# Pacing of the token-row scatter on the Pool queue in the FFN layers

A Trainium2 kernel in raw Bass, reviewed for correctness before it was run.

## The reference

~~~python
import numpy as np
import jax
import jax.numpy as jnp
def _softmax(x, axis=-1):
    return jax.nn.softmax(x, axis=axis)
def _gelu(x):
    return jax.nn.gelu(x, approximate=True)
def _silu(x):
    return jax.nn.silu(x)
def _sigmoid(x):
    return jax.nn.sigmoid(x)
def _layernorm(x, axis=-1, eps=1e-05):
    m = jnp.mean(x, axis=axis, keepdims=True)
    v = jnp.var(x, axis=axis, keepdims=True)
    return (x - m) / jnp.sqrt(v + eps)
def _scatter_add(tgt, idx, src, axis=0):
    return tgt.at[idx].add(src)
def _segment_sum(src, seg, n):
    return jax.ops.segment_sum(src, seg, n)
kernel_name = 'mk_macaron_d1_jaxref_r4_05bff1'
def setup_inputs(seed: int=0):
    np.random.seed(seed)
    _w = jnp.asarray
    def _L0_attn_setup():
        import jax, jax.numpy as jnp
        import numpy as np
        B, T, D_MODEL = (2, 256, 256)
        H, DEPTH = (8, 5)
        DH = D_MODEL // H
        key = jax.random.key(seed)
        k_x, k_wp, k_bp, k_wv, k_wo = jax.random.split(key, 5)
        x = jax.random.normal(k_x, (B, T, D_MODEL), dtype=jnp.float32)
        Wp = jax.random.normal(k_wp, (D_MODEL, H * DEPTH), dtype=jnp.float32) * 0.02
        bp = jnp.zeros((H * DEPTH,), dtype=jnp.float32)
        Wv = jax.random.normal(k_wv, (D_MODEL, D_MODEL), dtype=jnp.float32) * 0.02
        Wo = jax.random.normal(k_wo, (D_MODEL, D_MODEL), dtype=jnp.float32) * 0.02
        return {'x': x, 'Wp': Wp, 'bp': bp, 'Wv': Wv, 'Wo': Wo}
    _L0_attn_in = _L0_attn_setup()
    def _L0_ffn_setup():
        import math
        import jax, jax.numpy as jnp
        import numpy as np
        HIDDEN = 256
        INTER = 1024
        EXPERTS = 8
        B, T = (4, 512)
        EPS = 1e-12
        CAP_FACTOR = 1.0
        MIN_CAP = 4
        def layer_norm(x, g, b, eps=EPS):
            m = jnp.mean(x, axis=-1, keepdims=True)
            v = jnp.var(x, axis=-1, keepdims=True)
            return (x - m) * jax.lax.rsqrt(v + eps) * g + b
        def top1_gate(x, wg, capacity):
            logits = x @ wg
            gates = jax.nn.softmax(logits, axis=-1)
            E = wg.shape[-1]
            idx = jnp.argmax(gates, axis=-1)
            mask1 = jax.nn.one_hot(idx, E, dtype=gates.dtype)
            locations = jnp.cumsum(mask1, axis=0) - mask1
            mask1 = mask1 * (locations < capacity).astype(gates.dtype)
            gates1_s = jnp.sum(gates * mask1, axis=-1)
            loc_s = jnp.sum(locations * mask1, axis=-1).astype(jnp.int32)
            loc_oh = jax.nn.one_hot(loc_s, capacity, dtype=gates.dtype)
            combine = gates1_s[:, None, None] * mask1[:, :, None] * loc_oh[:, None, :]
            dispatch = jax.lax.stop_gradient((combine > 0).astype(x.dtype))
            return (combine, dispatch)
        key = jax.random.key(seed)
        ks = jax.random.split(key, 8)
        s = 0.02
        return {'x': jax.random.normal(ks[0], (B, T, HIDDEN), jnp.float32), 'attn_nw': jnp.ones((HIDDEN,), jnp.float32), 'attn_nb': jnp.zeros((HIDDEN,), jnp.float32), 'wg': jax.random.normal(ks[1], (HIDDEN, EXPERTS), jnp.float32) * s, 'inter_w': jax.random.normal(ks[2], (EXPERTS, HIDDEN, INTER), jnp.float32) * s, 'inter_b': jnp.zeros((EXPERTS, INTER), jnp.float32), 'output_w': jax.random.normal(ks[3], (EXPERTS, INTER, HIDDEN), jnp.float32) * s, 'output_b': jnp.zeros((EXPERTS, HIDDEN), jnp.float32), 'res_inter_w': jax.random.normal(ks[4], (HIDDEN, INTER), jnp.float32) * s, 'res_inter_b': jnp.zeros((INTER,), jnp.float32), 'res_output_w': jax.random.normal(ks[5], (INTER, HIDDEN), jnp.float32) * s, 'res_output_b': jnp.zeros((HIDDEN,), jnp.float32), 'res_coef': jax.random.normal(ks[6], (HIDDEN, 2), jnp.float32) * s}
    _L0_ffn_in = _L0_ffn_setup()
    _d = {'L0_attn_x': _L0_attn_in['x'], 'L0_attn_Wp': _L0_attn_in['Wp'], 'L0_attn_bp': _L0_attn_in['bp'], 'L0_attn_Wv': _L0_attn_in['Wv'], 'L0_attn_Wo': _L0_attn_in['Wo'], 'L0_ffn_attn_nw': _L0_ffn_in['attn_nw'], 'L0_ffn_attn_nb': _L0_ffn_in['attn_nb'], 'L0_ffn_wg': _L0_ffn_in['wg'], 'L0_ffn_inter_w': _L0_ffn_in['inter_w'], 'L0_ffn_inter_b': _L0_ffn_in['inter_b'], 'L0_ffn_output_w': _L0_ffn_in['output_w'], 'L0_ffn_output_b': _L0_ffn_in['output_b'], 'L0_ffn_res_inter_w': _L0_ffn_in['res_inter_w'], 'L0_ffn_res_inter_b': _L0_ffn_in['res_inter_b'], 'L0_ffn_res_output_w': _L0_ffn_in['res_output_w'], 'L0_ffn_res_output_b': _L0_ffn_in['res_output_b'], 'L0_ffn_res_coef': _L0_ffn_in['res_coef']}
    _x0 = _d['L0_attn_x']
    _d['L0_attn_x'] = jax.random.normal(jax.random.fold_in(jax.random.key(seed), 1), (2, 2048, 256), dtype=_x0.dtype)
    del _x0
    return _d
def reference(L0_attn_x, L0_attn_Wp, L0_attn_bp, L0_attn_Wv, L0_attn_Wo, L0_ffn_attn_nw, L0_ffn_attn_nb, L0_ffn_wg, L0_ffn_inter_w, L0_ffn_inter_b, L0_ffn_output_w, L0_ffn_output_b, L0_ffn_res_inter_w, L0_ffn_res_inter_b, L0_ffn_res_output_w, L0_ffn_res_output_b, L0_ffn_res_coef):
    def _L0_attn_ref(x, Wp, bp, Wv, Wo):
        import jax, jax.numpy as jnp
        import numpy as np
        B, T, D_MODEL = (2, 256, 256)
        H, DEPTH = (8, 5)
        DH = D_MODEL // H
        Bx, Tx, d = x.shape
        paths = jax.nn.sigmoid(x @ Wp + bp)
        paths = paths.reshape(Bx, Tx, H, DEPTH).transpose(0, 2, 1, 3)
        pq = paths[:, :, :, None, :]
        pk = paths[:, :, None, :, :]
        agree = pq * pk + (1.0 - pq) * (1.0 - pk)
        sim = jnp.cumprod(agree, axis=-1).sum(axis=-1) / DEPTH
        mask = jnp.triu(jnp.ones((Tx, Tx), dtype=bool), k=1)
        sim = jnp.where(mask[None, None], -jnp.inf, sim)
        attn = jax.nn.softmax(sim, axis=-1)
        V = (x @ Wv).reshape(Bx, Tx, H, DH).transpose(0, 2, 1, 3)
        ctx = jnp.einsum('bhqk,bhkd->bhqd', attn, V)
        ctx = ctx.transpose(0, 2, 1, 3).reshape(Bx, Tx, d)
        return ctx @ Wo
    def _L0_ffn_ref(x, attn_nw, attn_nb, wg, inter_w, inter_b, output_w, output_b, res_inter_w, res_inter_b, res_output_w, res_output_b, res_coef):
        import math
        import jax, jax.numpy as jnp
        import numpy as np
        HIDDEN = 256
        INTER = 1024
        EXPERTS = 8
        B, T = (4, 512)
        EPS = 1e-12
        CAP_FACTOR = 1.0
        MIN_CAP = 4
        def layer_norm(x, g, b, eps=EPS):
            m = jnp.mean(x, axis=-1, keepdims=True)
            v = jnp.var(x, axis=-1, keepdims=True)
            return (x - m) * jax.lax.rsqrt(v + eps) * g + b
        def top1_gate(x, wg, capacity):
            logits = x @ wg
            gates = jax.nn.softmax(logits, axis=-1)
            E = wg.shape[-1]
            idx = jnp.argmax(gates, axis=-1)
            mask1 = jax.nn.one_hot(idx, E, dtype=gates.dtype)
            locations = jnp.cumsum(mask1, axis=0) - mask1
            mask1 = mask1 * (locations < capacity).astype(gates.dtype)
            gates1_s = jnp.sum(gates * mask1, axis=-1)
            loc_s = jnp.sum(locations * mask1, axis=-1).astype(jnp.int32)
            loc_oh = jax.nn.one_hot(loc_s, capacity, dtype=gates.dtype)
            combine = gates1_s[:, None, None] * mask1[:, :, None] * loc_oh[:, None, :]
            dispatch = jax.lax.stop_gradient((combine > 0).astype(x.dtype))
            return (combine, dispatch)
        Bx, Tx, M = x.shape
        S = Bx * Tx
        E = wg.shape[-1]
        capacity = max(MIN_CAP, math.ceil(S / E * CAP_FACTOR))
        residual = x.reshape(S, M)
        attn_out = layer_norm(residual, attn_nw, attn_nb)
        combine, dispatch = top1_gate(attn_out, wg, capacity)
        dispatched = jnp.einsum('sec,sm->ecm', dispatch, attn_out)
        h = jax.nn.gelu(jnp.einsum('ecm,emi->eci', dispatched, inter_w) + inter_b[:, None, :], approximate=True)
        expert_out = jnp.einsum('eci,eim->ecm', h, output_w) + output_b[:, None, :]
        moe_out = jnp.einsum('sec,ecm->sm', combine, expert_out)
        rh = jax.nn.gelu(attn_out @ res_inter_w + res_inter_b, approximate=True)
        res_mlp_out = rh @ res_output_w + res_output_b
        coef = jax.nn.softmax(attn_out @ res_coef, axis=-1)
        out = res_mlp_out * coef[:, :1] + moe_out * coef[:, 1:]
        out = out + residual
        return out.reshape(Bx, Tx, M)
    x = L0_attn_x
    x = x + 0.5 * _L0_ffn_ref(_layernorm(x, axis=-1), L0_ffn_attn_nw, L0_ffn_attn_nb, L0_ffn_wg, L0_ffn_inter_w, L0_ffn_inter_b, L0_ffn_output_w, L0_ffn_output_b, L0_ffn_res_inter_w, L0_ffn_res_inter_b, L0_ffn_res_output_w, L0_ffn_res_output_b, L0_ffn_res_coef)
    x = x + _L0_attn_ref(_layernorm(x, axis=-1), L0_attn_Wp, L0_attn_bp, L0_attn_Wv, L0_attn_Wo)
    x = x + 0.5 * _L0_ffn_ref(_layernorm(x, axis=-1), L0_ffn_attn_nw, L0_ffn_attn_nb, L0_ffn_wg, L0_ffn_inter_w, L0_ffn_inter_b, L0_ffn_output_w, L0_ffn_output_b, L0_ffn_res_inter_w, L0_ffn_res_inter_b, L0_ffn_res_output_w, L0_ffn_res_output_b, L0_ffn_res_coef)
    return x
_drawn_inputs = setup_inputs
def setup_inputs(seed=0):
    import zlib
    import numpy as np
    out = dict(_drawn_inputs(seed))
    spreads = {'L0_attn_bp': (0.0, 0.8),
     'L0_ffn_attn_nw': (1.0, 0.6),
     'L0_ffn_attn_nb': (0.0, 0.8),
     'L0_ffn_inter_b': (0.0, 0.8),
     'L0_ffn_output_b': (0.0, 0.8),
     'L0_ffn_res_inter_b': (0.0, 0.769),
     'L0_ffn_res_output_b': (0.0, 0.283)}
    factors = {'L0_attn_Wp': 8.0,
     'L0_attn_Wv': 8.0,
     'L0_attn_Wo': 8.0,
     'L0_ffn_wg': 6.76,
     'L0_ffn_inter_w': 8.0,
     'L0_ffn_output_w': 8.0,
     'L0_ffn_res_coef': 5.495}
    for name, (base, spread) in spreads.items():
        noise = np.random.default_rng([zlib.crc32(name.encode()), seed]).standard_normal(out[name].shape)
        drawn = base * np.exp(spread * noise) if base else spread * noise
        out[name] = jnp.asarray(drawn.astype(out[name].dtype))
    for name, factor in factors.items():
        out[name] = (out[name] * factor).astype(out[name].dtype)
    return out
~~~

## The kernel before

This version passed the check below.

Parts that the change does not touch are left out, as marked.

~~~python
from contextlib import ExitStack
from collections import namedtuple
from math import sqrt
import concourse.bass as bass
from concourse import mybir
F32, F32R, F16, I32, U32 = (mybir.dt.float32, mybir.dt.float32r, mybir.dt.float16, mybir.dt.int32,
                            mybir.dt.uint32)
ALU = mybir.AluOpType
ACT = mybir.ActivationFunctionType
AX = mybir.AxisListType.X
P = 128
D = 256
KD = D // P
BATCH, SEQ = 2, 2048
TOKENS = BATCH * SEQ
NT = TOKENS // P
TT = 4
CH = TT * P
NC = TOKENS // CH
INTER = 1024
NK = INTER // P
NE = 8
CAP = TOKENS // NE
assert CAP == CH
NG = NE + 2
LN_EPS, FFN_EPS = 1e-5, 1e-12
H, DEPTH, DH = 8, 5, 32
NF = 2 ** DEPTH
ROW = D + 2
HG = 4
QC = SEQ // CH
MASKED = -30000.0
UP_BANKS = 2
H_RING, HS_RING = 2, 4
AHEAD = 2
EARLY = -1
LATE = (2, 1)
LAST = NC + NE - 1
# ... lines 39 to 43 left out
def macaron(nc, x, Wp, bp, Wv, Wo, nw, nb, wg, inter_w, inter_b, output_w, output_b,
            res_inter_w, res_inter_b, res_output_w, res_output_b, res_coef, out):
    x_tiles = x.rearrange("b (t p) d -> p (b t) d", p=P)
    slots_in = nc.dram_tensor("slots_in", [2 * TOKENS, ROW], F32).ap()
    moe_rows = nc.dram_tensor("moe_rows", [TOKENS + CAP, D], F32).ap()
    with ExitStack() as top:
        def sb(name, shape, dt=F32):
            return top.enter_context(nc.sbuf_tensor(name, shape, dt))
# ... lines 52 to 67 left out
        x_in = [top.enter_context(nc.semaphore(f"x_in{i}")) for i in range(3)]
        w1_in = top.enter_context(nc.semaphore("w1_in"))
# ... lines 70 to 114 left out
def constants(nc, mem, wg, res_coef, nw, nb, inter_b, res_inter_b, res_inter_w, x_tiles, x_in, w1_in):
    id32, id16, mask16, before16 = mem["id32"], mem["id16"], mem["mask16"], mem["before16"]
    NV = NE * NK + NK + 2 * KD
    with ExitStack() as ctx:
        rows = ctx.enter_context(nc.sbuf_tensor("vec_rows", [NV, P], F32))
        ids = ctx.enter_context(nc.sbuf_tensor("token_ids", [P, NT], I32))
        ranks = ctx.enter_context(nc.sbuf_tensor("rank_ids", [P, NE], I32))
        vec_ps = ctx.enter_context(nc.psum_tensor("vec_ps", [P, NV], F32))
        loaded = ctx.enter_context(nc.semaphore("c_loaded"))
        filled = ctx.enter_context(nc.semaphore("c_filled"))
        made = ctx.enter_context(nc.semaphore("c_made"))
        turned = ctx.enter_context(nc.semaphore("c_turned"))
# ... lines 127 to 175 left out
class Mlp:
    def __init__(self, nc, ctx, sems, tag):
        def sb(name, shape, dt=F32):
            return ctx.enter_context(nc.sbuf_tensor(f"{tag}_{name}", shape, dt))
        def sem(name):
            return sems.enter_context(nc.semaphore(f"{tag}_{name}"))
# ... lines 182 to 185 left out
        self.up_ps = [ctx.enter_context(nc.psum_tensor(f"{tag}_up{i}", [P, CH], F32)) for i in range(UP_BANKS)]
        self.down_ps = [ctx.enter_context(nc.psum_tensor(f"{tag}_down{i}", [P, CH], F32)) for i in range(TT)]
        self.side = [ctx.enter_context(nc.psum_tensor(f"{tag}_side{i}", [P, CH], F32)) for i in range(2)]
# ... lines 189 to 195 left out
    def split_x_hi(self, dve, c, source):
        if not (isinstance(c, int) and c == 0):
            dve.wait_ge(self.up_done, c * NK)
        self.nc.vector.tensor_copy(self.x_hi[:], source).then_inc(self.x_hid, 1)
# ... lines 200 to 202 left out
    def up(self, pe, c, k, w1_hi, w1_lo, first):
        nc = self.nc
        if not (first and k < UP_BANKS):
            pe.wait_ge(self.gelu_done, c * NK + (k - UP_BANKS + 1))
        bank = self.up_ps[k % UP_BANKS]
# ... lines 208 to 215 left out
    def gelu(self, act, c, k, bias, first):
        act.wait_ge(self.up_done, c * NK + (k + 1))
        if not (first and k < H_RING):
            act.wait_ge(self.h_split, c * NK + (k - H_RING + 1))
        if not (first and k < HS_RING):
            act.wait_ge(self.down_done, c * NK + (k - HS_RING + 1))
        for to in (self.h[:, k % H_RING, :], self.h_hi[:, k % HS_RING, :]):
            i = self.nc.scalar.activation(to, self.up_ps[k % UP_BANKS][:], ACT.Gelu_apprx_tanh, bias=bias)
        i.then_inc(self.gelu_done, 1)
    def split_h(self, dve, c, k, first):
        nc = self.nc
        dve.wait_ge(self.gelu_done, c * NK + (k + 1))
        if not (first and k < HS_RING):
            dve.wait_ge(self.down_done, c * NK + (k - HS_RING + 1))
        h, hi, lo = self.h[:, k % H_RING, :], self.h_hi[:, k % HS_RING, :], self.h_lo[:, k % HS_RING, :]
        nc.vector.tensor_tensor(lo, h, hi, ALU.subtract).then_inc(self.h_split, 1)
    def down(self, pe, c, k, w2_hi, w2_lo, first):
        nc = self.nc
        pe.wait_ge(self.h_split, c * NK + (k + 1))
        if k == 0 and not first:
            pe.wait_ge(self.evacuated, c)
        for t in range(TT):
# ... lines 238 to 244 left out
    def tensor_chunk(self, pe, c, weights, first=False, beside=None):
        for s in range(NK + AHEAD):
            if beside and s == UP_BANKS and EARLY in beside:
                beside[EARLY]()
            if s < NK:
                w1_hi, w1_lo, _, _ = weights(pe, s, True)
                self.up(pe, c, s, w1_hi, w1_lo, first)
            if s >= AHEAD:
                k = s - AHEAD
                _, _, w2_hi, w2_lo = weights(pe, k, False)
                self.down(pe, c, k, w2_hi, w2_lo, first)
                if beside and k in beside:
                    beside[k]()
def load_table(nc, mem, act, func):
    nc.scalar.activation(mem["act_idle"][:], mem["minus_half"][:, 0:1], func)
def split_sems(ctx, nc, tag, names):
    return {n: ctx.enter_context(nc.semaphore(f"{tag}_{n}")) for n in names.split()}
def wait_carried(nc, dve, scratch, sem, value):
    dve.wait_ge(sem, value)
    nc.vector.memset(scratch, 0.0)
W_RING, W_AHEAD = 8, 4
class ExpertFeed:
    WEIGHT_CHUNKS = NC // 2
    ROW_CHUNKS = NC // 2 + -(-TT * ROW // (KD * CH))
    def __init__(self, nc, aT_all, w_in, rows_in, inter_w, output_w, slots_in):
        n = self.WEIGHT_CHUNKS * CH
        assert n == KD * INTER == NK * D
        flat = aT_all[:].rearrange("p c k n -> p (c k n)")
        end = NC * KD * CH
        self.raw1 = flat[:, end - n:end].rearrange("p (h k n) -> p h k n", h=2, k=KD)
        self.raw2 = flat[:, end - 2 * n:end - n].rearrange("p (h k d) -> p h k d", h=2, d=D)
        self.rows = flat[:, end - 2 * n - TT * ROW:end - 2 * n].rearrange("p (t d) -> p t d", d=ROW)
        self.w_in, self.rows_in = w_in, rows_in
        self.w1_rows = inter_w.rearrange("e (k p) n -> e p k n", p=P)
        self.w2_rows = output_w.rearrange("e (k p) n -> e p k n", p=P)
        self.in_rows = slots_in.rearrange("(c t p) d -> c p t d", t=TT, p=P)
    def load_half(self, sp, e, half, sem, value):
        HALF = NK // 2
        sp.wait_ge(sem, value)
        sp.dma_start(self.raw1[:, half], self.w1_rows[e, :, :, half * HALF * P:(half + 1) * HALF * P]).then_inc(self.w_in[half], 16)
        sp.dma_start(self.raw2[:, half], self.w2_rows[e, :, half * HALF:(half + 1) * HALF, :]).then_inc(self.w_in[half], 16)
    def load_rows(self, sp, e, waits):
        for sem, value in waits:
            sp.wait_ge(sem, value)
        sp.dma_start(self.rows, self.in_rows[e]).then_inc(self.rows_in, 16)
def ffn_programs(nc, ctx, sems, mem, layer, x_tiles, x_in, res_w1, res_w2, res_b2, inter_w, output_w, output_b, slots_in,
                 moe_rows, out, w1_in):
    last_layer = layer == 1
    NORMED = layer
    first_late = NC - LATE[layer]
    to_rows = out if last_layer else moe_rows
    tag = f"f{layer}"
    x_all, wgc, vecT = mem["x_all"], mem["wgc"], mem["vecT"]
    def sb(name, shape, dt=F32):
        return ctx.enter_context(nc.sbuf_tensor(f"{tag}_{name}", shape, dt))
    m = Mlp(nc, ctx, sems, tag)
    w1 = [sb(f"w1_{n}", [P, KD, INTER], F32R) for n in ("hi", "lo")]
    w2 = [sb(f"w2_{n}", [P, NK, D], F32R) for n in ("hi", "lo")]
    part = sb("part", [P, TT, D])
    b2 = sb("b2", [P, D])
    c0, c1 = sb("c0", [P, NT]), sb("c1", [P, NT])
    idle = sb("idle", [P, 1])
    aT_all = sb("aT_all", [P, NC, KD, CH])
    flat = aT_all[:].rearrange("p c k n -> p (c k n)")
    raw1 = flat[:, 0:KD * INTER].rearrange("p (k n) -> p k n", k=KD)
    raw2 = flat[:, KD * INTER:KD * INTER + NK * D].rearrange("p (k n) -> p k n", k=NK)
    with nc.sbuf_tensor(f"{tag}_y_all", [P, NT, ROW], F32) as y_all:
        pass
    ew1 = [sb(f"ew1_{n}", [P, W_RING, KD, P], F32R) for n in ("hi", "lo")]
    ew2 = [sb(f"ew2_{n}", [P, W_RING, D], F32R) for n in ("hi", "lo")]
    sb("y_all_rest", [P, NT * ROW - 2 * W_RING * (KD * P + D)])
    aT = sb("aT", [P, KD, CH])
    zeros = sb("zeros", [P, ROW])
    stats = sb("stats", [P, TT, 6])
    mv, var, rstd, y = mem["mv"], mem["var"], mem["rstd"], mem["y"]
    lin = sb("lin", [P, 2, TT])
    logits = sb("logits", [P, NT, NG])
    logits_T = sb("logits_T", [P, P])
    dif, th = sb("dif", [P, TT]), sb("th", [P, TT])
    eb2 = sb("eb2", [P, 2, D])
    vacant, token, weight = (sb(n, [P, TT]) for n in ("vacant", "token", "weight"))
    weight_now = sb("weight_now", [P, TT])
    pool_idle = sb("pool_idle", [P, 1])
    to = sb("to", [P, TT], U32)
    top, eq = sb("top", [P, NT]), sb("eq", [P, NT, NE])
    lm, ex = sb("lm", [P, NT, NE]), sb("ex", [P, NT, NE])
    best, hot, hot16 = sb("best", [P, NT]), sb("hot", [P, NT, NE]), sb("hot16", [P, NT, NE], F16)
    incl, locs = sb("incl", [P, NE, NT]), sb("locs", [P, NE, NT])
    loc, keep, base = sb("loc", [P, NT]), sb("keep", [P, NT]), sb("base", [P, NT])
    t0, t1, rec = sb("t0", [P, NT]), sb("t1", [P, NT]), sb("rec", [P, NT])
    scatter_at = sb("scatter_at", [P, NT], U32)
    s = split_sems(sems, nc, tag, "stat_chain var_ready rstd_ready y_ready turned aT_all_ready lin_ready x_made "
                   "logits_done logits_read dif_ready th_ready updated gate lm_ready ex_ready hot_ready "
                   "counted placed scatter_ready scattered b2_in zeros_ready zeroed w_hid w_split rows_in e_turned "
                   "e_aT_ready e_hid e_split done_ready idled token_chain token_read to_ready stored "
                   + ("x_out last_in last_out" if last_layer else "moe_zeroed"))
    eb2_in = [sems.enter_context(nc.semaphore(f"{tag}_eb2_in{i}")) for i in range(2)]
    e_in = [sems.enter_context(nc.semaphore(f"{tag}_e_in{i}")) for i in range(2)]
    feed = ExpertFeed(nc, aT_all, e_in, s["rows_in"], inter_w, output_w, slots_in)
    cols = [slice(0, INTER // 2), slice(INTER // 2, INTER)]
    pieces = [([w[:, :, cols[0]] for w in w1], mem["w1_first"][:]), ([w[:] for w in w2], raw2),
              ([w[:, :, cols[1]] for w in w1], raw1[:, :, cols[1]])]
    w_in = [w1_in] + [sems.enter_context(nc.semaphore(f"{tag}_w_in{i}")) for i in range(1, 3)]
    NB = NE * NK + NK
    gain = [vecT[:, NB + k:NB + k + 1] for k in range(KD)]
    shift = [vecT[:, NB + KD + k:NB + KD + k + 1] for k in range(KD)]
    b1 = [vecT[:, NE * NK + k:NE * NK + k + 1] for k in range(NK)]
    def sync(sp):
        w1_rows, w2_rows = (w.rearrange("(k p) n -> p k n", p=P) for w in (res_w1, res_w2))
        sp.dma_start(pieces[1][1], w2_rows).then_inc(w_in[1], 16)
        sp.dma_start(pieces[2][1], w1_rows[:, :, cols[1]]).then_inc(w_in[2], 16)
        sp.dma_start(b2[:], whole(res_b2, P)).then_inc(s["b2_in"], 16)
        if layer == 0:
            for c in range(2, NC):
                load_x(nc, mem, sp, x_tiles, x_in, c)
        sp.wait_ge(s["zeros_ready"], 1)
        for rows, width, done in ((slots_in, ROW, "zeroed"),) + (((moe_rows, D, "moe_zeroed"),) if layer == 0 else ()):
            for i in range(TOKENS // CH):
                sp.dma_start(rows[i * CH:(i + 1) * CH, :].rearrange("(p a) d -> p a d", a=TT),
                             zeros[:, 0:width].unsqueeze(1).to_broadcast([P, TT, width])).then_inc(s[done], 16)
        def store_x(c, at, after=None):
            if last_layer:
                sp.wait_ge(s["updated"], c + 1 if after is None else after)
                sp.dma_start(out[at:at + CH, :].rearrange("(t p) d -> p t d", p=P),
                             x_all[:, c * TT:(c + 1) * TT, :]).then_inc(s["x_out"], 16)
        def load_eb2(e, half):
            sp.dma_start(eb2[:, half, :], output_b[e].rearrange("(a n) -> a n", a=1).to_broadcast([P, D])).then_inc(eb2_in[half], 16)
        HALF = NK // 2
        store_x(0, TOKENS)
        for c in range(4):
            store_x(c, c * CH)
        if last_layer:
            sp.wait_ge(s["x_made"], NC)
        store_x(NC - 1, (NC - 1) * CH, 4)
        for half in range(2):
            feed.load_half(sp, 0, half, m.x_split, feed.WEIGHT_CHUNKS)
            load_eb2(half, half)
        for c in (4, 5):
            store_x(c, c * CH)
        feed.load_rows(sp, 0, [(m.x_split, feed.ROW_CHUNKS), (s["scattered"], 16 * NT)])
        feed.load_rows(sp, 1, [(s["e_turned"], 1), (s["token_read"], 1)])
        feed.load_half(sp, 1, 0, s["e_split"], HALF)
        store_x(6, 6 * CH)
        feed.load_half(sp, 1, 1, s["e_split"], 2 * HALF)
        with sp.Fori(1, NE // 2) as i:
            for half in range(2):
                e = i * 2 + half
                feed.load_rows(sp, e, [(s["e_turned"], e), (s["token_read"], e)])
                feed.load_half(sp, e, 0, s["e_split"], (e - 1) * NK + HALF)
                sp.wait_ge(m.evacuated, first_late + (e - 1))
                load_eb2(e, half)
                feed.load_half(sp, e, 1, s["e_split"], (e - 1) * NK + 2 * HALF)
        if last_layer:
            rows = out[(NC - 1) * CH:NC * CH, :].rearrange("(t p) d -> p t d", p=P)
            sp.wait_ge(s["stored"], 16 * TT * NE)
            sp.dma_start(y[:], rows).then_inc(s["last_in"], 16)
            for half in range(2):
                at = slice(half * TT // 2, (half + 1) * TT // 2)
                sp.wait_ge(s["updated"], NC - 1 + half + 1)
                sp.dma_start(rows[:, at, :], y[:, at, :]).then_inc(s["last_out"], 16)
            sp.wait_ge(s["last_out"], 32)
    def gpsimd(pool):
        nc.gpsimd.memset(zeros[:], 0.0).then_inc(s["zeros_ready"], 1)
        nc.gpsimd.tensor_scalar(y_all[:, :, D], mem["spare"][:], 1.0 - TOKENS, None, ALU.add)
        def power(a):
            pool.wait_ge(s["var_ready"], a + 1 - NORMED)
            nc.gpsimd.tensor_tensor(rstd[:, a % 2].rearrange("p a t -> p (a t)"), var[:, a % 2].rearrange("p a t -> p (a t)"),
                                    mem["minus_half"][:], ALU.pow).then_inc(s["rstd_ready"], 1)
        def x_of(a):
            mean, r = mv[:, a % 2, :, 0], rstd[:, a % 2, 0, :]
            if a < NORMED:
                nc.gpsimd.tensor_copy(y_all[:, a * TT:(a + 1) * TT, 0:D], y[:])
            else:
                pool.wait_ge(s["y_ready"], a + 1 - NORMED)
            if a:
                pool.wait_ge(s["x_made"], a)
            nc.gpsimd.tensor_scalar(lin[:, 0, :], r, 0.5, 1.0, ALU.mult, ALU.add)
            nc.gpsimd.tensor_tensor(lin[:, 1, :], mean, r, ALU.mult).then_inc(s["lin_ready"], 1)
            pool.wait_ge(s["lin_ready"], a * 2 + 1)
            nc.gpsimd.tensor_scalar(lin[:, 1, :], lin[:, 1, :], -0.5, None, ALU.mult).then_inc(s["lin_ready"], 1)
            pool.wait_ge(s["lin_ready"], a * 2 + 2)
            for t in range(TT):
                i = nc.gpsimd.tensor_scalar(x_all[:, a * TT + t, :], x_all[:, a * TT + t, :], lin[:, 0, t:t + 1],
                                            lin[:, 1, t:t + 1], ALU.mult, ALU.add)
            i.then_inc(s["x_made"], 1)
        if not NORMED:
            power(0)
        for a in range(1, NC):
            power(a)
            x_of(a - 1)
        x_of(NC - 1)
        pool.wait_ge(s["x_made"], NC)
        pool.wait_ge(s["scatter_ready"], 1)
        pool.wait_ge(s["zeroed"], 16 * (TOKENS // CH))
        for t in range(NT):
            nc.gpsimd.indirect_dma_start(
                out=slots_in, out_offset=bass.IndirectOffsetOnAxis(ap=scatter_at[:, t:t + 1], axis=0),
                in_=y_all[:, t, :], in_offset=None).then_inc(s["scattered"], 16)
        pool.wait_ge(s["scattered"], 16 * NT)
        def give_back(e, first=False):
            if not first:
                pool.wait_ge(s["idled"], e)
            pool.wait_ge(s["to_ready"], e + 1)
            pool.wait_ge(s["done_ready"], e + 1)
            nc.gpsimd.tensor_tensor(pool_idle[:], mem["minus_half"][:, 0:1], mem["minus_half"][:, 0:1],
                                    ALU.mult).then_inc(s["idled"], 1)
            for t in range(TT):
                nc.gpsimd.indirect_dma_start(
                    out=to_rows, out_offset=bass.IndirectOffsetOnAxis(ap=to[:, t:t + 1], axis=0),
                    in_=part[:, t, :], in_offset=None, **how).then_inc(s["stored"], 16)
        how = dict(compute_op=ALU.add) if last_layer else {}
        if last_layer:
            pool.wait_ge(s["x_out"], 16 * (NC + 1))
        else:
            pool.wait_ge(s["moe_zeroed"], 16 * (TOKENS // CH))
        give_back(0, first=True)
        with pool.Fori(1, NE) as e:
            give_back(e)
        pool.wait_ge(s["stored"], 16 * TT * NE)
    def vector(dve, beside=None):
        v = nc.vector
        def stats_of(a):
            if not NORMED and a in (1, 2):
                dve.wait_ge(x_in[a], 16 if a == 1 else 16 * (NC - 2))
            if a >= 2:
                dve.wait_ge(s["x_made"], a - 1)
            n = (a - NORMED) * 2
            for t in range(TT):
                i = v.bn_stats(stats[:, t, :], x_all[:, a * TT + t, :])
            i.then_inc(s["stat_chain"], 1)
            wait_carried(nc, dve, idle[:], s["stat_chain"], n + 1)
            for t in range(TT):
                i = v.bn_aggr(mv[:, a % 2, t, :], stats[:, t, :])
            i.then_inc(s["stat_chain"], 1)
            dve.wait_ge(s["stat_chain"], n + 2)
            v.tensor_scalar(var[:, a % 2, 0, :], mv[:, a % 2, :, 1], LN_EPS, None, ALU.add)
            v.tensor_scalar(var[:, a % 2, 1, :], mv[:, a % 2, :, 1], 1.0 + FFN_EPS, FFN_EPS * LN_EPS, ALU.mult,
                            ALU.add).then_inc(s["var_ready"], 1)
        def y_of(a):
            dve.wait_ge(s["rstd_ready"], a + 1 - NORMED)
            for t in range(TT):
                i = v.tensor_scalar(y_all[:, a * TT + t, 0:D], x_all[:, a * TT + t, :], mv[:, a % 2, t, 0:1],
                                    rstd[:, a % 2, 1, t:t + 1], ALU.subtract, ALU.mult)
            i.then_inc(s["y_ready"], 1)
        def logits_of(a):
            dve.wait_ge(s["logits_done"], a + 1)
            if a < NC:
                i = v.tensor_copy(logits_T[:], m.side[0][:, 0:P])
            if a:
                rows = slice((a - 1) * TT, a * TT)
                i = v.tensor_copy(logits[:, rows, :], m.side[0][:, P:2 * P].rearrange("p (t g) -> p t g", t=TT)[:, :, 0:NG])
            i.then_inc(s["logits_read"], 1)
            if a:
                dve.wait_ge(s["logits_read"], a + 1)
                v.tensor_tensor(dif[:], logits[:, rows, NE], logits[:, rows, NE + 1], ALU.subtract).then_inc(s["dif_ready"], 1)
        def mix_of(a):
            dve.wait_ge(s["th_ready"], a + 1)
            v.tensor_scalar(c0[:, bass.ds(a * TT, TT)], th[:], 0.25, 0.25, ALU.mult, ALU.add)
            v.tensor_scalar(c1[:, bass.ds(a * TT, TT)], th[:], -0.25, 0.25, ALU.mult, ALU.add)
        def empty(c, turn):
            if turn > c:
                dve.wait_ge(s["stored"], 16 * TT * NE)
            if turn == 0:
                dve.wait_ge(s["b2_in"], 16)
            dve.wait_ge(m.down_done, turn * NK + NK)
            for t in range(TT):
                i = v.tensor_tensor(part[:, t, :], m.down_ps[t][:, 0:D], b2[:], ALU.add)
            i.then_inc(m.evacuated, 1)
            dve.wait_ge(m.evacuated, turn + 1)
            dve.wait_ge(s["x_made"], c + 1)
            for t in range(TT):
                i = v.scalar_tensor_tensor(x_all[:, c * TT + t, :], part[:, t, :], c0[:, c * TT + t:c * TT + t + 1],
                                           x_all[:, c * TT + t, :], ALU.mult, ALU.add)
            i.then_inc(s["updated"], 1)
        def empty_last():
            c, half = NC - 1, TT // 2
            dve.wait_ge(s["stored"], 16 * TT * NE)
            if last_layer:
                dve.wait_ge(s["last_in"], 16)
            dve.wait_ge(m.down_done, LAST * NK + NK)
            for n in range(2):
                for t in range(n * half, (n + 1) * half):
                    i = v.tensor_tensor(part[:, t, :], m.down_ps[t][:, 0:D], b2[:], ALU.add)
                i.then_inc(m.evacuated, 1)
                dve.wait_ge(m.evacuated, LAST + n + 1)
                for t in range(n * half, (n + 1) * half):
                    x = y[:, t, :] if last_layer else x_all[:, c * TT + t, :]
                    i = v.scalar_tensor_tensor(x, part[:, t, :], c0[:, c * TT + t:c * TT + t + 1], x, ALU.mult, ALU.add)
                i.then_inc(s["updated"], 1)
        def rows_T(c):
            return aT_all[:, NC - 1 - c]
        def mlp(c, beside=None, turn=None):
            turn = c if turn is None else turn
            for k in range(NK):
                if k == NK - 1:
                    dve.wait_ge(s["aT_all_ready"], c + 2)
                    m.split_x_hi(dve, turn + 1, rows_T(c + 1))
                m.split_h(dve, turn, k, turn == 0)
                if k == NK - 1:
                    m.split_x_lo(dve, turn + 1, rows_T(c + 1))
                for f in (beside or {}).get(k, ()):
                    f()
            empty(c, turn)
        def mlp_before_experts(c, beside, after):
            for k in range(NK):
                m.split_h(dve, c, k, False)
                for f in beside.get(k, ()):
                    f()
            dve.wait_ge(s["e_aT_ready"], 1)
            m.split_x_hi(dve, c + 1, aT[:])
            m.split_x_lo(dve, c + 1, aT[:])
            for f in after:
                f()
            empty(c, c)
        def mlp_last(beside):
            for k in range(NK):
                m.split_h(dve, LAST, k, False)
                for f in beside.get(k, ()):
                    f()
            empty_last()
        def norms(c):
            a, b, d = c * 3 + 1, c * 3 + 2, c * 3 + 3
            at = {0: [lambda: stats_of(a)], 2: [lambda: logits_of(d - 3), lambda: y_of(a)], 3: [], 4: [],
                  5: [lambda: logits_of(a)], 6: [lambda: mix_of(d - 3)]}
            if c:
                at[0].insert(0, lambda: mix_of(a - 3))
                at[4].append(lambda: mix_of(b - 3))
            if b < NC:
                at[3].append(lambda: stats_of(b))
                at[4].append(lambda: y_of(b))
                at[5].append(lambda: stats_of(d))
                at[7] = [lambda: logits_of(b), lambda: y_of(d)]
            else:
                at[7] = [lambda: logits_of(NC)]
            return at
        if not NORMED:
            dve.wait_ge(x_in[0], 16)
            stats_of(0)
            y_of(0)
        for i, (parts, raw) in enumerate(pieces):
            dve.wait_ge(s["w_hid"], i + 1)
            v.tensor_tensor(parts[1], raw, parts[0], ALU.subtract).then_inc(s["w_split"], 1)
            if i == 0:
                dve.wait_ge(s["aT_all_ready"], 1)
                m.split_x_hi(dve, 0, rows_T(0))
                m.split_x_lo(dve, 0, rows_T(0))
        mlp(0, norms(0))
        chain = [0]
        def link(i):
            chain[0] += 1
            i.then_inc(s["gate"], 1)
            dve.wait_ge(s["gate"], chain[0])
        rank = mem["rank"][:].unsqueeze(1).to_broadcast([P, NT, NE])
        gates = logits[:, :, 0:NE]
        def bc_e(ap):
            return ap.unsqueeze(2).to_broadcast([P, ap.shape[1], NE])
        def choose():
            link(v.tensor_reduce(top[:], gates, AX, ALU.max))
            v.tensor_tensor(lm[:], gates, bc_e(top[:]), ALU.subtract).then_inc(s["lm_ready"], 1)
            link(v.tensor_tensor(eq[:], gates, bc_e(top[:]), ALU.is_equal))
            link(v.tensor_tensor(eq[:], eq[:], rank, ALU.mult))
        def choose_one():
            link(v.tensor_reduce(best[:], eq[:], AX, ALU.max))
            link(v.tensor_tensor(hot[:], rank, bc_e(best[:]), ALU.is_equal))
            v.tensor_copy(hot16[:], hot[:]).then_inc(s["hot_ready"], 1)
            link(v.tensor_scalar(base[:], best[:], float(-CAP), float(NE * CAP), ALU.mult, ALU.add))
        def place():
            dve.wait_ge(s["counted"], 1)
            before = m.side[1][:, 0:NE * NT].rearrange("p (e t) -> p e t", e=NE)
            total = m.side[1][:, NE * NT:2 * NE * NT].rearrange("p (e t) -> p e t", e=NE)
            flat = "p e t -> p (e t)"
            link(v.tensor_tensor_scan(incl[:].rearrange(flat), mem["same_expert"][:].rearrange(flat),
                                      m.side[1][:, NE * NT:2 * NE * NT], 0.0, ALU.mult, ALU.add))
            link(v.tensor_tensor(locs[:], incl[:], total, ALU.subtract))
            i = v.tensor_tensor(locs[:], locs[:], before, ALU.add)
            i.then_inc(s["placed"], 1)
            dve.wait_ge(s["placed"], 1)
            link(v.tensor_tensor(eq[:], locs[:].rearrange("p e t -> p t e"), hot[:], ALU.mult))
            link(v.tensor_reduce(loc[:], eq[:], AX, ALU.add))
        def address():
            spare = mem["spare"][:]
            link(v.tensor_scalar(keep[:], loc[:], float(CAP), None, ALU.is_lt))
            link(v.tensor_tensor(t1[:], loc[:], base[:], ALU.add))
            link(v.tensor_tensor(t1[:], t1[:], spare, ALU.subtract))
            link(v.tensor_tensor(t1[:], t1[:], keep[:], ALU.mult))
            link(v.tensor_tensor(t1[:], t1[:], spare, ALU.add))
# ... lines 631 to 641 left out
        def split_w(e, k):
            HALF = NK // 2
# ... lines 644 to 664 left out
        def expert(e, parity, first=False, last=False):
            c = e + first_late
            for k in range(NK):
# ... lines 668 to 682 left out
                if k == NK - 1:
                    m.split_x_lo(dve, c + 1, following)
                if not (last and k + W_AHEAD >= NK):
                    if not (first and k + W_AHEAD < W_RING):
                        dve.wait_ge(m.down_done, c * NK + (k + W_AHEAD - W_RING + 1))
                    split_w(e, k + W_AHEAD)
# ... lines 689 to 697 left out
        def first_weights(k):
            if k == 0:
                dve.wait_ge(s["scattered"], 16 * NT)
            split_w(0, k)
        mlp_before_experts(first_late - 1, {6: [lambda: first_weights(0), lambda: tokens_of(0)], 7: [lambda: first_weights(1)]},
# ... lines 703 to 711 left out
    def scalar(act, beside=None):
# ... lines 713 to 758 left out
        def expert(e, last=False):
            for k in range(NK):
                m.gelu(act, e + first_late, k, vecT[:, bass.ds(e * NK + k, 1)], False)
                if k == 4 and not last:
                    slots_T(e + 1)
        mlp(first_late - 1, {7: [lambda: slots_T(0, True)]})
# ... lines 765 to 769 left out
    def tensor(pe, beside=None):
# ... lines 771 to 799 left out
        def weights(pe, k, is_up, first=False):
            if first and k in ((0, NK // 2) if is_up else (0,)):
                pe.wait_ge(s["w_split"], (1 if k == 0 else 3) if is_up else 2)
            n = slice(k * P, (k + 1) * P)
# ... lines 804 to 851 left out
NPROJ = D + H * DEPTH
V_RING = SEQ // P + 2 * TT
PRODUCTS = ((0, 0), (0, 1), (1, 0))
NG2, NP2 = H // HG, HG // 2
STEPS = [(c, g, j) for c in range(QC) for g in range(NG2) for j in range(TT * (c + 1))]
NSTEP = len(STEPS)
P_RING = 5
TURNS = TT * 16
# ... lines 860 to 865 left out
BESIDE = [
# ... lines 867 to 881 left out
PIECES = [
# ... lines 883 to 912 left out
def attention_programs(nc, ctx, sems, mem, ffn, Wp, bp, Wv, Wo, moe_rows):
    x_all = mem["x_all"]
    def sb(name, shape, dt=F32):
        return ctx.enter_context(nc.sbuf_tensor(f"a_{name}", shape, dt))
    def ps(name, shape):
        return ctx.enter_context(nc.psum_tensor(f"a_{name}", shape, F32))
# ... lines 919 to 925 left out
    KT = [early_keys[:, 0], early_keys[:, 1], late_keys[:, 0], late_keys[:, 1]]
    QT = sb("QT", [P, 2, H, CH], F16)
    V = sb("V", [P, V_RING, D])
# ... lines 929 to 940 left out
    S = [ps(f"S{i}", [P, 2, CH]) for i in range(NP2)]
# ... lines 942 to 948 left out
    moe_in = [sems.enter_context(nc.semaphore(f"a_moe_in{i}")) for i in range(3)]
    s_done = [sems.enter_context(nc.semaphore(f"a_s_done{i}")) for i in range(NP2)]
    exp_done = [sems.enter_context(nc.semaphore(f"a_exp_done{i}")) for i in range(NP2)]
    steps = [(b, c, g, j) for b in range(BATCH) for c, g, j in STEPS]
    NS = len(steps)
# ... lines 954 to 972 left out
    for q in ones_order:
        ones_of_group.setdefault(group_of(q), []).append(q)
    pairs = [q for q, (b, c, g, j) in enumerate(steps) if j % 2 == 0 and summed_pair(c, g, j)]
    pair_number = {q: i for i, q in enumerate(pairs)}
    def v_tile(n, t):
# ... lines 978 to 981 left out
    pieces = {start_of(n) // 2 + k: what for n in range(NC) for k, what in PIECES[n].items()}
    read_in = {w[1]: k for k, what in pieces.items() for w in what if w[0] == "read" and w[2] == TT - 1}
    def kept_number(n, g):
        return n // QC * NG2 + g
# ... lines 986 to 1059 left out
    def tensor(pe):
# ... lines 1061 to 1096 left out
        def output(n, half, bank):
            pe.wait_ge(s["ctx_ready"], NG2 * (n + 1) + (half if n == NC - 1 else 0))
            for t in range(2):
                for a, b in PRODUCTS:
                    for g in range(NG2):
                        tokens = slice((half * 2 + t) * P, (half * 2 + t + 1) * P)
                        i = nc.tensor.matmul(bank[:, t * D:(t + 1) * D], ctx_parts[a][:, g, tokens], wo[b][:, g, :],
                                             start=((a, b, g) == (0, 0, 0)), stop=(a == 1 and g == NG2 - 1))
            i.then_inc(s["wo_done"], 1)
        def misc_free(what):
# ... lines 1107 to 1116 left out
        def scores(q, hp):
            b, c, g, j = steps[q]
            lo = lo_of(q)
            if hp == 0 and q == start_of(b * QC + c):
                pe.wait_ge(s["kT_done"], (b * QC + c + 1) * TURNS)
                pe.wait_ge(s["qT_done"], (b * QC + c + 1) * TURNS)
# ... lines 1123 to 1135 left out
        def contexts(q):
            b, c, g, j = steps[q]
            n, lo, G = b * QC + c, lo_of(q), group_of(q)
            for hp in range(NP2):
                pe.wait_ge(exp_done[hp], q + 1)
            if j == 0 and G >= 2:
                n_before = (G - 2) // NG2
                if n_before % QC == 0:
# ... lines 1144 to 1151 left out
        def ones(q):
            G, lo = group_of(q), lo_of(q)
            if q in pair_number:
                pe.wait_ge(s["summed"], pair_number[q] + 1)
            if q == ones_of_group[G][0] and G:
                pe.wait_ge(s["dd_ready"], G)
            for i in range(HG):
# ... lines 1159 to 1190 left out
    def scalar(act):
# ... lines 1192 to 1233 left out
        def rest():
# ... lines 1235 to 1239 left out
            for q in range(NS):
                for hp in range(NP2):
                    exps(q, hp)
                G = group_of(q)
                if G and q == first_of[G] + (2 if G % (QC * NG2) else 0):
                    read_denominators(G - 1)
                what, n, part = beside.get(q - 1, (None, None, None))
# ... lines 1247 to 1256 left out
    def vector(dve):
        v = nc.vector
        CHAIN, FCHAIN = 2, DEPTH + 2
# ... lines 1260 to 1344 left out
        def keep(n, g):
            G = n * NG2 + g
# ... lines 1347 to 1353 left out
        def divide(n, g, half=None):
            G = n * NG2 + g
# ... lines 1356 to 1413 left out
_INS = ["L0_attn_x", "L0_attn_Wp", "L0_attn_bp", "L0_attn_Wv", "L0_attn_Wo", "L0_ffn_attn_nw", "L0_ffn_attn_nb",
        "L0_ffn_wg", "L0_ffn_inter_w", "L0_ffn_inter_b", "L0_ffn_output_w", "L0_ffn_output_b",
        "L0_ffn_res_inter_w", "L0_ffn_res_inter_b", "L0_ffn_res_output_w", "L0_ffn_res_output_b", "L0_ffn_res_coef"]
def kernel(**inputs):
# ... lines 1418 to 1423 left out
    for name in _INS:
        a = _np.ascontiguousarray(inputs[name])
        arrays[f"in_{name}"] = a
        args.append(nc.dram_tensor(f"in_{name}", a.shape, _mybir.dt.from_np(a.dtype), kind="ExternalInput").ap())
    args.append(nc.dram_tensor("out_0", (TOKENS + CAP, D), _mybir.dt.from_np(_np.dtype("float32")),
# ... lines 1429 to 1433 left out
~~~

## The change

The FFN program scatters 32 token tiles into the expert slot table with indirect DMAs issued from the Pool queue. The change limits how many of these scatters are outstanding. From the seventh tile on, before every second issue, Pool waits until all but four of the scatters issued so far are counted on `scattered`, so at most six are in flight. The addresses, the data and the final wait for all 32 are unchanged.

~~~diff
--- before.py
+++ after.py
@@ -436,8 +436,10 @@
         pool.wait_ge(s["x_made"], NC)
         pool.wait_ge(s["scatter_ready"], 1)
         pool.wait_ge(s["zeroed"], 16 * (TOKENS // CH))
         for t in range(NT):
+            if t >= 6 and t % 2 == 0:
+                pool.wait_ge(s["scattered"], 16 * (t - 4))
             nc.gpsimd.indirect_dma_start(
                 out=slots_in, out_offset=bass.IndirectOffsetOnAxis(ap=scatter_at[:, t:t + 1], axis=0),
                 in_=y_all[:, t, :], in_offset=None).then_inc(s["scattered"], 16)
         pool.wait_ge(s["scattered"], 16 * NT)
~~~

## The check

The check is the build for the chip, then a run in the instruction-level simulator with its race detector on. The run must end, and the outputs must be finite and agree with the reference within bounds. The ways it can end:

A. it passes
B. a data race: two accesses to the same memory (SBUF, PSUM or DRAM) that nothing orders, a PSUM bank conflict among them
C. a semaphore race: a wait that different increments can meet, or an increment or clear that is not ordered with a wait and can change what the wait sees
D. deadlock or hang: instructions wait on each other for ever, whether the build finds the cycle, the simulator stops, or the run times out
E. NaN or inf turns up in an output or on the way
F. wrong values: finite, but they differ from the reference by more than the check allows
G. a read of memory that was never written or still holds another tile's data, or an access out of bounds
H. the build refuses the kernel: no space, an operand or instruction that the hardware rules do not allow, or a check of the builder such as low-precision accumulation
I. the chip stops the program with an error

## The review, before the run

The change touches one loop in `gpsimd`, which is built for both layers (`f0`, `f1`). Each layer has its own `scattered` semaphore, so nothing carries over between them.

**Liveness.** The wait is `pool.wait_ge(s["scattered"], 16 * (t - 4))`, reached after exactly `t` scatters have been issued. The values are:
- t=6: wait for 32, with 96 issued.
- t=8: wait for 64, with 128 issued.
- t=30: wait for 416, with 480 issued.

The target is always 64 below what has been issued. The DMAs already issued need nothing further from Pool, because `x_made`, `scatter_ready` and `zeroed` were all waited for before the loop. No cycle arises. The total stays 32 × 16 = 512, which is what `16 * NT` asks for at the end of the loop, in `first_weights` and in `load_rows(0, ...)`.

**Data order.**
- `y_all` and `scatter_at` are written before the loop and only read in it.
- The first `TOKENS` rows of `slots_in` are zero-filled, and Pool waits for the full `zeroed` count before scattering.
- The weight rings that reuse `y_all`'s space are written only after `dve.wait_ge(s["scattered"], 16 * NT)`.
- The new waits only add order, so no new data race can appear. Values, NaN and bounds are as in the passing version.

**Build.** No new semaphore, tile or operand is added. A Pool wait with a constant is already used throughout.

**Semaphore order.** This is the place that deserves the least trust. Before the change, every visible wait on `scattered` asked for the total of everything ever added to it, so only one set of increments could meet it. The new waits ask for part of a count that several unordered DMAs share.

At t=6 the semaphore can receive 16 from each of scatters 0 to 5. None of the six has been ordered before another by any wait. The threshold of 32 can be met by scatters 0 and 1, by 4 and 5, or by partial counts from all six. At t=8 the threshold is 64 with up to 128 arriving. If scatters 0 and 1 are the slow ones, the wait passes while both are still in flight. The wait therefore does not identify which transfers finished.

The Trainium skill's "DMA: Bandwidth & Descriptors" page describes this case. Each DMA's increment of 16 is a count of engines that finish independently. With two DMAs in flight on one semaphore, a later one's early completions can fill an earlier one's count. It also says that sharing a queue or an engine does not order completion, so issuing all scatters from Pool does not help.

No data depends on which scatters have landed at the intermediate points, so on values alone the throttle is harmless. A detector that checks semaphores does not need a wrong value, however. It needs only a wait that different increments can satisfy.

The surrounding code avoids this form:
- `x_in` is split into three semaphores. The last is waited for at `16 * (NC - 2)`, the total of six loads, although chunk 2 alone would be enough for `stats_of(2)`.
- `eb2_in` and `e_in` are split by half, and `w_in` by piece.
- `x_out`, `zeroed`, `moe_zeroed`, `last_out` and `stored` are waited for at totals in the code shown.
- `load_rows` for a later expert waits on `e_turned` first, so the previous load should already be consumed before another increment to `rows_in` can be issued.

What could let it pass is a detector that treats DMAs of one Pool queue as completing in order. Then 32 could only mean scatters 0 and 1. Nothing shown supports that, and the semaphore layout of the passing kernel argues against it.

The first doubtful wait is at t=6 in layer 0, waiting for 32 with six scatters outstanding.

Chances: A 17%, B 2%, C 76%, D 2%, E 0.5%, F 1%, G 0.5%, H 0.5%, I 0.5%.

Forecast: C

## The result

The version failed with a semaphore race.

~~~text
SemaphoreRace: Pool (I-526) waits for semaphore $135 f0_scattered >= 32, which can be met by Pool (I-508) (incremented it to 16), Pool (I-511) (incremented it to 32) and also by Pool (I-520) (incremented it to 80), Pool (I-523) (incremented it to 96): on hardware the wait may pass after either.
~~~

## The repair

A later version passed the same check. Against the failing version:

~~~diff
--- before.py
+++ after.py
@@ -431,20 +431,20 @@
             power(0)
         for a in range(1, NC):
             power(a)
             x_of(a - 1)
         x_of(NC - 1)
         pool.wait_ge(s["x_made"], NC)
         pool.wait_ge(s["scatter_ready"], 1)
         pool.wait_ge(s["zeroed"], 16 * (TOKENS // CH))
         for t in range(NT):
-            if t >= 6 and t % 2 == 0:
-                pool.wait_ge(s["scattered"], 16 * (t - 4))
+            if t and t % TT == 0:
+                pool.wait_ge(s["scattered"], 16 * t)
             nc.gpsimd.indirect_dma_start(
                 out=slots_in, out_offset=bass.IndirectOffsetOnAxis(ap=scatter_at[:, t:t + 1], axis=0),
                 in_=y_all[:, t, :], in_offset=None).then_inc(s["scattered"], 16)
         pool.wait_ge(s["scattered"], 16 * NT)
         def give_back(e, first=False):
             if not first:
                 pool.wait_ge(s["idled"], e)
             pool.wait_ge(s["to_ready"], e + 1)
             pool.wait_ge(s["done_ready"], e + 1)
~~~

## Why

The fault is the new pair of lines in the scatter loop:

`if t >= 6 and t % 2 == 0:`
`pool.wait_ge(s["scattered"], 16 * (t - 4))`

All scatters of a layer add 16 to the one semaphore `scattered`. When the wait at trip `t` is reached, `t` scatters have been issued and can bring the count to 16·t, but the wait asks for only 16·(t − 4). Nothing orders the scatters already issued among themselves, so the wait does not say which of them have finished.

The message can be counted out. A threshold of 32 occurs only at t=6, since 16·(6 − 4) = 32. `f0_scattered` puts it in layer 0.

Six scatters precede that wait, and in issue order they bring the count to 16, 32, 48, 64, 80 and 96. I-508 (to 16) and I-511 (to 32) are therefore the scatters of t=0 and t=1. I-520 (to 80) and I-523 (to 96) are those of t=4 and t=5. I-526 is the wait.

In issue order the first two meet the wait. If the last two land first, they add the same 32 and meet it just as well. The tool reports these two readings of one wait.

The twelve later waits, t=8 to t=30, have the same shape: 64 asked with 128 issued, up to 416 asked with 480 issued. The message shown names only the first, so the tool's verdict on them, and on layer 1, is not shown.

The repair replaces both lines:

`if t and t % TT == 0:`
`pool.wait_ge(s["scattered"], 16 * t)`

The threshold is what removes the fault. At trip `t` exactly 16·t has been issued, so the count can reach the threshold only when every scatter issued so far has finished. At t=4 that is 64 of 64, and at t=28 it is 448 of 448. No subset of the increments can stand in for another. After each wait the semaphore has settled, and only the next four scatters can move it.

The condition sets the batch size. With `TT` equal to 4, there are seven waits and at most four scatters in flight. Using 16·t with the old condition should also satisfy the check by the same reasoning (not run).

This is a cure, because the wait now means what it says. It changes the pacing: the failing version meant to refill while four remained outstanding, and the repair drains to zero before each new batch. No run shown gives the time of either.

A window that slides can use a semaphore per slot in flight, for example `t % 6` over six semaphores, each waited for at its own full count before reuse. The final wait, `first_weights` and `load_rows` would then have to cover all six, for example by waiting on each (not run).

Nothing else takes part. The scatter's operands, the `zeroed` wait before it and the closing `pool.wait_ge(s["scattered"], 16 * NT)` are the same in all three versions.

Two things stay open. The message does not say why the scatters of t=2 and t=3 are not listed. It also does not show whether the checker models partial counts from several DMAs or only whole increments of 16.

## On a chip

The ambiguity is real on a chip: the Trainium skill's "DMA: Bandwidth & Descriptors" page says that a DMA's 16 increments come from engines that finish independently, and that DMAs in flight on one semaphore can fill each other's count. By the code it should not corrupt data, since the visible readers of `slots_in` and the reuse of `y_all`'s space wait for `16 * NT`. What suffers is the throttle, which bounds missing increments and not whole scatters: at t=6, a count of 32 can be made of partial counts while all six scatters are unfinished.

## The review in hindsight

The forecast was right, and for the reason the tool gave. The step that decided it was putting numbers on the first new wait: "The threshold of 32 can be met by scatters 0 and 1, by 4 and 5, or by partial counts from all six." The message names those two pairs. The review also kept the absence of a data consequence apart from the semaphore question, so a harmless value argument did not carry the forecast to A.

There is one flaw, in what it says of the throttle. The intent says "at most six are in flight", and the review later calls the throttle "harmless" on values without returning to that claim. Its own remark about partial counts undoes it. If all six scatters can be unfinished when the wait at t=6 passes, then t=6 and t=7 are issued on top and eight can be unfinished. The wait bounds missing increments, 64 of them, and not unfinished transfers.

## What to carry to other kernels

When a wait is added in the middle of a stream of DMAs that share a semaphore, compare its threshold with everything that any engine can have issued on that semaphore by then. If the threshold is less, and nothing earlier has settled the rest or orders it behind the transfers counted, different transfers can meet it, and the race detector can refuse it, as here, even where no data depends on the answer. Wait for the full count issued, or give each transfer in flight its own semaphore and wait for that one's full count before reuse; issuing all of them from one queue does not order their completion.
